# A change to a kernel

A Trainium2 kernel in raw Bass. Each change is traced through the code before it is run; then its result is given, and at the end why.

## The inputs

The reference program's inputs, by name, type and shape:

~~~text
L0_attn_u: float32 [2, 2048, 512]
L0_attn_W_in: float32 [1160, 512]
L0_attn_conv_w: float32 [640, 1, 4]
L0_attn_conv_b: float32 [640]
L0_attn_W_out: float32 [512, 512]
L0_attn_A_log: float32 [8]
L0_attn_D_param: float32 [8]
L0_attn_dt_bias: float32 [8]
L0_ffn_W_up: float32 [2048, 512]
L0_ffn_W_gate: float32 [2048, 512]
L0_ffn_W_down: float32 [512, 2048]
~~~

## The kernel

This version passes the check below. Parts that the changes do not touch are left out, as marked.

~~~python
from contextlib import ExitStack
import concourse.bass as bass
from concourse import mybir
F32 = mybir.dt.float32
F16 = mybir.dt.float16
F8 = mybir.dt.float8e4
ALU = mybir.AluOpType
ACT = mybir.ActivationFunctionType
AX = mybir.AxisListType
P = 128
B, L, D, E = 2, 2048, 512, 2048
H, N, HD = 8, 64, 64
KD, KE = D // P, E // P
TG = 512
CH = TG // P
NG = B * L // TG
# ... lines 17 to 22 left out
XS = 2.0 ** 9
HS = 2.0 ** -5
HT, HE, HK = TG // 2, D // 2, KE // 2
AS = 2.0 ** 7
A_MIN = -200.0
def macaron_kernel(nc, u, w_up, w_gate, w_down, w_in, w_out, conv_w, conv_b, head_par, out):
# ... lines 29 to 37 left out
    with top:
        xa = sb(top, "xa", [P, 3, CH, D])
        spare = sb(top, "spare", [P, 20 * D])
        ws = spare[:, 0:4096].bitcast(F8).rearrange("p (s k e) -> p s k e", s=4, k=2)
        s_done = sem(top, "s_done")
# ... lines 43 to 46 left out
        wd = sb(top, "wd", [P, 7, HK, HE], F8)
# ... lines 48 to 55 left out
        tern_done = sem(top, "tern_done")
        out_scale = sb(top, "out_scale", [P, 1])
# ... lines 58 to 68 left out
        behind = late[:, KD * E - 4 * HT:]
# ... lines 70 to 72 left out
        def after(n):
            return n + 1
        def start_counts(eng, counting, head_start=()):
# ... lines 76 to 81 left out
        def ffn_part(tag, first):
            ctx = ExitStack()
            with ctx:
# ... lines 85 to 95 left out
                tr_both = ps(ctx, tag + "tr_ps", [P, 2 * TG])
                tr_ps = [tr_both[:, TG * i:TG * (i + 1)] for i in range(2)]
                NC = 1
# ... lines 99 to 103 left out
                tst = spare[:, 8704:9728].rearrange("p (o d) -> p o d", o=4)
# ... lines 105 to 109 left out
                ug_done = sem(ctx, tag + "ug_done")
                sil_done = sem(ctx, tag + "sil_done")
                hid_done = sems(ctx, tag + "hid_done", 2)
# ... lines 113 to 116 left out
                down_done = sem(ctx, tag + "down_done")
# ... lines 118 to 128 left out
                ln_step = sem(ctx, tag + "ln_step")
                rh_done = sem(ctx, tag + "rh_done")
                rl_done = sem(ctx, tag + "rl_done")
                st_turned = sem(ctx, tag + "st_turned")
                if first:
                    ones = sb(ctx, "ones", [P, P])
                    raw_u = spare[:, 0:16 * D]
                    flat_hi, flat_lo = (v[:, :, :, :].rearrange("p k s t -> p (k s t)") for v in (hhi, hlo))
# ... lines 137 to 145 stand in the diff
                    half = sb(ctx, "half", [P, 3])
                    nhalf = sb(ctx, "nhalf", [P, 3])
                    rscale = sb(ctx, "rscale", [P, 1])
                    prod = sb(ctx, "prod", [P, 2])
# ... lines 150 to 159 left out
                    up_done = sem(ctx, "up_done")
# ... lines 161 to 163 left out
                    t_done = sem(ctx, "t_done")
# ... lines 165 to 173 left out
                def raw_q(w, q):
                    if w == 2:
                        return raw_d[q]
                    at = q if w == 0 else 3 - q
                    return (raw_u, raw_g)[w][:, at * 2048:(at + 1) * 2048]
                TERNARY = ([(0, 0, 0, P), (0, 2, 0, P), (0, 0, P, 256), (0, 2, P, 256), (0, 0, 256, 512)]
                           + [(1, 0, 0, P), (1, 2, 0, P), (1, 0, P, 256), (1, 2, P, 256)]
# ... lines 181 to 188 stand in the diff
                SIGNED = [n for n in range(N_TERN) if n not in OWN]
                def sign_at(n):
                    return SIGNED.index(n)
                def pieces_after(i):
                    n = T_EARLY + sum(T_AFTER[:i])
                    return range(n, n + T_AFTER[i])
                def piece(n):
                    w, q, e0, e1 = TERNARY[n]
                    src = raw_q(w, q).rearrange("p (k e) -> p k e", k=4)[:, :, e0:e1]
                    if w < 2:
                        dst = (wu, wg)[w][:, :, q * 512 + e0:q * 512 + e1]
                    elif (q // 2, e0) == (0, HE):
                        dst = b12[:, 4 * q:4 * q + 4, :]
                    else:
                        dst = wd[:, {(0, 0): 0, (1, 0): 1, (1, HE): 2}[q // 2, e0], 4 * (q % 2):4 * (q % 2) + 4, :]
# ... lines 204 to 210 stand in the diff
                def scale_bank(w):
                    return gate_ps[1][:, 0:PARTIAL[1]] if w == 1 else down_ps[:, 0:PARTIAL[w]]
# ... lines 213 to 218 left out
                def two(ap):
                    return ap.rearrange("p (a t) -> p a t", a=2)
# ... lines 221 to 224 left out
                T_ORDER = ("P5", "P7", "P6", "P4")
# ... lines 226 to 250 left out
                def sums_of(g, p):
                    return sums[p % 2 if g >= NC else 0]
                def sum_parts(g, p):
                    A12, A11, A22, A21 = (h[:, p % 2, k, :] for k in range(4))
                    return A11, A12, A21, A22, [sums_of(g, p)[:, k, :] for k in range(4)]
                def pair_sums_start(eng, ops, g, p):
# ... lines 257 to 264 stand in the diff
                            eng.wait_ge(hlo_done[1], after(HK // 2 * g))
                    elif p:
                        eng.wait_ge(hlo_done[(p - 1) % 2], after(HK // 2 * g + (p - 1) // 2 + 1))
                    else:
                        eng.wait_ge(hlo_done[1], after(HK // 2 * g))
                    ops.tensor_tensor(S1, A21, A22, ALU.add).then_inc(sum_step, 1)
                    ops.tensor_tensor(S3, A11, A21, ALU.subtract).then_inc(sum_step, 1)
                def pair_sums_end(eng, ops, g, p):
                    n = 4 * (HK * g + p)
                    A11, A12, A21, A22, (S1, S2, S3, S4) = sum_parts(g, p)
                    eng.wait_ge(sum_step, after(n + 1))
                    ops.tensor_tensor(S2, S1, A11, ALU.subtract).then_inc(sum_step, 1)
                    eng.wait_ge(sum_step, after(n + 3))
                    ops.tensor_tensor(S4, A12, S2, ALU.subtract).then_inc(sum_step, 1)
                def pair_sums(eng, ops, g, p):
                    pair_sums_start(eng, ops, g, p)
                    pair_sums_end(eng, ops, g, p)
                with nc.Block() as block:
# ... lines 283 to 289 stand in the diff
                            sp.sem_inc(sp_free, 1)
                            for dst, src in zip(xst, rows[g % 2]):
                                sp.dma_start_transpose(dst.rearrange("p (n t) -> p n t", t=P),
                                                       src.rearrange("p c o d -> p (c o d)")).then_inc(st_turned, 16)
                        def load(g, src, at):
                            sp.dma_start(xa[:, slot(g), :, :], src[:, CH * at:CH * at + CH, :]).then_inc(x_in, 16)
                        def store(g):
                            sp.wait_ge(res_done, res_at(g, STEPS[-1]))
                            sp.dma_start(out_v[:, CH * g:CH * g + CH, :], xa[:, slot(g), :, :]).then_inc(x_out, 16)
                        if first:
                            load(0, u_v, 0)
                            for w in (0, 1, 2):
                                for q in range(4):
                                    if (w, q) == (2, 1):
                                        sp.wait_ge(tr_done, after(KD))
                                    sp.dma_start(raw_q(w, q), raws[w][0][:, q * 2048:(q + 1) * 2048])\
                                      .then_inc(raw_in[4 * w + q], 16)
                            sp.wait_ge(x_in, 16)
                            load(1, u_v, 1)
                            sp.wait_ge(tern_done, N_TERN)
                            load(2, u_v, 2)
                        else:
                            load(2, out_v, 2)
                            sp.wait_ge(chunks_out, 16 * CH * NG)
                            load(1, out_v, 1)
                        for g in range(NG):
                            if NC <= g + 1 < NG:
# ... lines 317 to 323 stand in the diff
                            if g < NG - 1:
                                sp.wait_ge(x_out, 16 * (g + 1))
                            if g + 3 < NG + first:
                                load(g + 3, *((u_v, g + 3) if first and g + 3 < NG else (out_v, (g + 3) % NG)))
                        if not first:
                            sp.wait_ge(x_out, 16 * NG)
                    @block.gpsimd
                    def _(pool):
# ... lines 332 to 340 left out
                        def inv_std(g):
                            pool.wait_ge(var_done, after(g + 1))
                            nc.gpsimd.tensor_tensor(rstd[:, :], var[:, :], neg_half[:, :], ALU.pow)\
                              .then_inc(rstd_done, 1)
                        def low_parts(g, p, part, src_sums):
                            pool.wait_ge(hhi_done, after(2 * (HK * g + p) + part + 1))
                            n = at_first(p)
                            for a, b, src in (((0, n, h[:, p % 2, 0:n, :]),), ((n, 3, h[:, p % 2, n:3, :]), (3, 7, src_sums)))[part]:
# ... lines 349 to 372 stand in the diff
                                    inv_std(1)
                                    pool.wait_ge(tern_done, 2 + AT_DOWN[0])
                                for n in range(2):
                                    pool.wait_ge(hhi_done, after(2 * p + n + 1))
# ... lines 377 to 392 stand in the diff
                                if p == 2:
                                    inv_std(g + 1)
                                low_parts(g, p, 0, sums[0])
# ... lines 396 to 413 stand in the diff
                            seven(g, g + 2)
                        seven(NG - 2, None)
                        seven(NG - 1, NG if first else None)
                    @block.scalar
                    def _(act):
# ... lines 419 to 425 stand in the diff
                            nc.scalar.activation(flat_hi[:, at:at + n], raw_q(w, q)[:, 0:n], ACT.Abs,
                                                 accum_out=wsum[:, w, q:q + 1]).then_inc(abs_done, 1)
                        def high_part(k):
                            act.wait_ge(tr_done, after(k + 1))
                            nc.scalar.activation(xhi[:, k], by_tile(first_tr(k)[:, :]), ACT.Copy, scale=XS)\
                              .then_inc(xhi_done, 1)
                        def sign(n):
                            w, m, src, dst = piece(n)
                            j = sign_at(n)
                            if j == 0:
                                for i in range(2):
                                    act.wait_ge(xlo_done[i], after(1))
                            elif j == 1:
                                act.wait_ge(sil_done, after(4))
                            else:
                                act.wait_ge(tern_done, 1 + SIGNED[j - 2])
                            act.wait_ge(sc_done, HALF_AT[w])
                            nc.scalar.activation(m, src, ACT.Sign, bias=half[:, w:w + 1]).then_inc(sign_done, 1)
                        def copy_transposed(k):
                            act.wait_ge(tr_done, after(KD + k + 1))
                            nc.scalar.activation(xnt[:, k, :], tr_ps[k % 2][:, :], ACT.Copy).then_inc(xlo_done[k % 2], 1)
                        def rows_high(g, c):
                            n = 2 * (g - NC) + c
                            if g - 2 >= NC:
# ... lines 450 to 463 stand in the diff
                            else:
                                act.wait_ge(ug_done, after(KE * g + i + 1))
                            act.wait_ge(hlo_done[i // 2 % 2], after(HK // 2 * g + i // 4))
                            nc.scalar.activation(halves(i, i // 2 % 2), two(acc), ACT.Silu,
                                                 scale=silu_scale[:, 0:1]).then_inc(sil_done, 1)
                        if first:
# ... lines 470 to 476 left out
                            abs_sum(0, 3, 1024)
                            high_part(2)
                            high_part(3)
                            for q in range(3):
# ... lines 481 to 487 stand in the diff
                            nc.scalar.activation(hhi[:, p, 0:4, :], h[:, p % 2, :, :], ACT.Copy).then_inc(hhi_done, 2)
                        def hid_high(g, p):
                            for half in range(2):
                                act.wait_ge(hid_done[half], after(HK * g + p + 1))
                            n = at_first(p)
                            nc.scalar.activation(hhi[:, p, 0:n, :], h[:, p % 2, 0:n, :], ACT.Copy).then_inc(hhi_done, 1)
                            if n < 3:
                                nc.scalar.activation(hhi[:, p, n:3, :], h[:, p % 2, n:3, :], ACT.Copy)
                        def sums_high(g, p):
                            act.wait_ge(sum_step, after(4 * (HK * g + p) + 4))
                            nc.scalar.activation(hhi[:, p, 3:7, :], sums_of(g, p), ACT.Copy).then_inc(hhi_done, 1)
                        def direct_group():
                            for i in range(3):
                                silu(0, i)
                            sign(T_EARLY - 4)
                            silu(0, 3)
# ... lines 504 to 520 stand in the diff
                                rows_high(2, c)
                        def group(g):
                            for i in range(KE):
# ... lines 524 to 533 left out
                        def up_first(g, p):
                            act.wait_ge(p_done, product_at(g, "P2", p))
                            act.wait_ge(hlo_done[p % 2], after(HK // 2 * g + p // 2))
                            nc.scalar.activation(h[:, p % 2, 0:2, :], two(A_ps[p % 2][:, :]), ACT.Silu,
                                                 scale=silu_scale[:, 0:1]).then_inc(sil_done, 1)
                        def up_second(g, p):
                            act.wait_ge(p_done, product_at(g, "P3", p))
                            nc.scalar.activation(h[:, p % 2, 2:4, :], two(B_ps[:, :]), ACT.Silu,
                                                 scale=silu_scale[:, 0:1]).then_inc(sil_done, 1)
# ... lines 543 to 557 left out
                        def seven(g):
                            copy_p1(g, 0)
                            for p in range(HK):
                                if p == 0:
                                    copy_p5(g, 0)
                                    copy_u2(g, 0)
                                up_first(g, p)
                                if p:
                                    copy_u2(g, p)
                                if p:
                                    hid_high(g, p - 1)
                                    sums_high(g, p - 1)
                                up_second(g, p)
                                if p < HK - 1:
                                    copy_p1(g, p + 1)
                                    copy_p5(g, p + 1)
                            hid_high(g, HK - 1)
                            sums_high(g, HK - 1)
                            if g + 2 < NG:
                                for c in range(2):
                                    rows_high(g + 2, c)
                            if first and g == NG - 1:
                                for k in range(KD):
                                    copy_transposed(k)
# ... lines 582 to 588 left out
                    def _(dve):
# ... lines 590 to 592 left out
                        def stats(g, c):
                            if c == 0:
                                dve.wait_ge(x_in, 16 * (g + 1) if first else 16 * max(g, 2))
                            nc.vector.bn_stats(stat[:, c, :], xa[:, slot(g), c, :]).then_inc(stat_done, 1)
# ... lines 597 to 606 left out
                        def normalize(g, dst):
                            dve.wait_ge(rstd_done, after(g + 1))
                            for c in range(CH):
                                last = normal(g, c, dst[:, c, :])
                            last.then_inc(xn_done, 1)
                        def rows_start(g, c):
# ... lines 613 to 619 stand in the diff
                            normal(g, c, tr_ps[0][:, :]).then_inc(ln_step, 1)
                            normal(g, c + 2, spare[:, 8704:9216]).then_inc(ln_step, 1)
                        def rows_sums(g, c):
                            n = 6 * (2 * (g - NC) + c)
                            B12, B22, T2, T4 = (tst[:, i, :] for i in range(4))
                            B11, B21, T1, T3 = (tr_ps[i][:, a:a + HE] for i in range(2) for a in (0, HE))
                            if first and n == 0:
                                dve.wait_ge(tern_done, N_TERN)
                            dve.wait_ge(ln_step, after(n + 2))
                            nc.vector.tensor_tensor(T1, B12, B11, ALU.subtract).then_inc(ln_step, 1)
                            nc.vector.tensor_tensor(T3, B22, B12, ALU.subtract).then_inc(ln_step, 1)
                            dve.wait_ge(ln_step, after(n + 3))
                            nc.vector.tensor_tensor(T2, B22, T1, ALU.subtract).then_inc(ln_step, 1)
# ... lines 633 to 643 stand in the diff
                            dve.wait_ge(xhi_done, after(k + 1))
                            nc.vector.scalar_tensor_tensor(xlo[:, k], by_tile(first_tr(k)[:, :]), XS, xhi[:, k],
# ... lines 646 to 652 stand in the diff
                                                           ALU.mult, ALU.mult).then_inc(hid_done[i % 2], 1)
                        def add_product(g, name):
                            j = ORDER.index(name)
                            dve.wait_ge(down_done, down_at(g, name))
                            for n, (row, column) in enumerate(PRODUCT[name][2]):
                                if n == 0 and j:
                                    dve.wait_ge(res_done, res_at(g, STEPS[j - 1]))
                                dst = xa[:, slot(g), 2 * row:2 * row + 2, HE * column:HE * (column + 1)]
                                src = bank(name).rearrange("p (m d) -> p m d", m=2)
# ... lines 662 to 665 left out
                        def add_products(g, ln):
                            for name in ORDER:
# ... lines 668 to 670 left out
                                elif ln is not None and ln < NG:
                                    for do, c in STEPS_OF.get(name, ()):
                                        do(ln, c)
                            if g == NG - 2:
                                dve.sem_inc(rl_done, 2)
                        def direct_group(between):
# ... lines 677 to 688 stand in the diff
                                if i == KE - 2:
                                    rows_start(1, 0)
                                    rows_sums(1, 0)
# ... lines 692 to 708 stand in the diff
                            add_tile(3)
                        def add_tile(t):
                            done = (0, 1, 2, STEPS[2], STEPS[-1])
                            dve.wait_ge(down_done, down_tile(t))
                            if t:
                                dve.wait_ge(res_done, after(done[t]))
                            dst = xa[:, 0, t, :]
                            nc.vector.scalar_tensor_tensor(dst, down_ps[:, D * (t % 2):D * (t % 2 + 1)], out_scale[:, 0:1],
                                                           dst, ALU.mult, ALU.add).then_inc(res_done, done[t + 1] - done[t])
# ... lines 718 to 753 left out
                        def hidden_first(g, p):
                            dve.wait_ge(p_done, product_at(g, "P4", p))
                            dve.wait_ge(sil_done, after(KE * g + 2 * p + 1))
                            at = h[:, p % 2, 0:2, :]
                            nc.vector.scalar_tensor_tensor(at, at, hid_scale[:, 0:1], two(C_ps[:, :]), ALU.mult, ALU.mult)\
                              .then_inc(hid_done[0], 1)
                        def seven(g):
                            ln = g + 2 if g + 2 < NG else NG if first and g == NG - 1 else None
                            for p in range(HK):
                                if p:
                                    pair_sums(dve, nc.vector, g, p - 1)
                                up_sum(g, p)
                                gate_sum(g, p)
                                if ln is not None and p in (3, 4):
                                    stats(ln, 2 * p - 6)
                                    stats(ln, 2 * p - 5)
                                if ln is not None and p == 5:
                                    variance(ln)
                                hidden_second(g, p)
                                hidden_first(g, p)
                            pair_sums(dve, nc.vector, g, HK - 1)
                            add_products(g, ln)
# ... lines 776 to 783 left out
                        def step(ins):
                            steps[0] += 1
                            ins.then_inc(sc_done, 1)
                            dve.wait_ge(sc_done, steps[0])
                        def abs_half(w, q):
                            dve.wait_ge(raw_in[4 * w + q], 16)
                            at = 4 if (w, q) != (0, 3) else 5
                            nc.vector.tensor_reduce(wsum[:, w, at:at + 1], raw_q(w, q)[:, 1024:2048], AX.X, ALU.add,
                                                    apply_absolute_value=True).then_inc(abs_half_done, 1)
                        def abs_whole(w, q):
                            dve.wait_ge(raw_in[4 * w + q], 16)
                            nc.vector.tensor_reduce(wsum[:, w, q:q + 1], raw_q(w, q), AX.X, ALU.add,
                                                    apply_absolute_value=True).then_inc(abs_half_done, 1)
                        def weight_scale(w):
# ... lines 798 to 804 stand in the diff
                                                        ALU.mult, ALU.add).then_inc(sc_done, 1)
                            dve.wait_ge(sc_done, steps[0])
                        def whole_scale(w):
                            step(nc.vector.tensor_scalar(scale[:, w:w + 1], total[:, w:w + 1], 1.0 / (D * E), Q_EPS,
                                                         ALU.mult, ALU.add))
                        def mask(n):
                            w, m, src, dst = piece(n)
                            nc.vector.tensor_scalar(m, src, nhalf[:, w:w + 1], None, ALU.is_lt).then_inc(mask_done, 1)
                        def combine(n):
                            w, m, src, dst = piece(n)
                            if w == 2 and TERNARY[n][1:3] == (0, HE):
                                dve.wait_ge(tern_done, n)
                            if n in OWN:
                                dve.wait_ge(mask_done, OWN.index(n) + 1)
                            else:
                                dve.wait_ge(sign_done, sign_at(n) + 1)
                            nc.vector.scalar_tensor_tensor(dst, src, half[:, w:w + 1], m, ALU.is_gt,
# ... lines 822 to 837 stand in the diff
                            abs_half(0, 3)
                            low_part(1)
                            weight_scale(0)
                            for n in range(2):
                                mask(n)
# ... lines 843 to 865 left out
                    def _(pe):
                        start_counts(pe, [ug_done, down_done, p_done]
                                     + ([tr_done] if first else []), done_before)
                        def transposes(n, k):
# ... lines 870 to 876 left out
                            to = tr_ps[k % 2] if n else first_tr(k)
# ... lines 878 to 881 left out
                        def up_gate(g, i):
                            pe.wait_ge(hid_done[i % 2], after(HK * g + i // 2))
                            pe.sem_inc(pe_free, 1)
                            up_or_gate(i, 0)
                            up_or_gate(i, 1).then_inc(ug_done, 1)
                        def up_or_gate(i, which, k0=0, k1=KD, acc=None):
                            e, w = block_of(i), (wu, wg)[which]
                            if acc is None:
                                acc = (up_ps, gate_ps)[which][i % 2][:, :]
                            if first:
                                pe.wait_ge(tern_done, 1 + max(n for n, (v, q, e0, e1) in enumerate(TERNARY)
                                                              if v == which and q == e // 4 and e0 <= e % 4 * P < e1))
                            for k in range(k0, k1):
                                for part in (xhi, xlo):
                                    last = nc.tensor.matmul(acc, w[:, k, e * P:(e + 1) * P], part[:, k],
                                                            start=(k == 0 and part is xhi),
                                                            stop=(k == KD - 1 and part is xlo))
                            return last
                        def product(g, name, m, p0=0, p1=HK):
                            weight, kind, _ = PRODUCT[name]
                            j = ORDER.index(name)
                            if m == 0 and p0 == 0:
                                if BANK[j] == 2:
                                    pe.wait_ge(sil_done, after(KE * (g + 1) - 1))
# ... lines 906 to 913 left out
                                    pe.wait_ge(hlo_done[p % 2], after(HK // 2 * g + p // 2 + 1))
                            pe.sem_inc(pe_free, 1)
# ... lines 916 to 922 stand in the diff
                                    last = nc.tensor.matmul(at, part[:, p, kind, m * P:(m + 1) * P], wd[:, weight, p, :],
                                                            start=(p == 0 and part is hhi and (m == 0 or name != "P3")),
                                                            stop=(p == HK - 1 and part is hlo), skip_group_check=(name == "P3"))
                            if m == 1 and p1 == HK:
                                last.then_inc(down_done, 1)
# ... lines 928 to 940 left out
                        def down_tile_of(t, p0, p1):
# ... lines 942 to 948 left out
                            for p in range(p0, p1):
                                for upper in range(2):
                                    kind = 2 * (t // 2) + 1 - upper
                                    for part in (hhi, hlo):
                                        for j in range(2):
                                            w = (b12 if j else wd[:, 0, :, :], wd[:, 2 if j else 1, :, :])[upper]
                                            at = D * (t % 2) + HE * j
# ... lines 956 to 959 left out
                                                                    skip_group_check=True)
                            if p1 == HK:
# ... lines 962 to 968 stand in the diff
                            for t in range(2):
                                down_tile_of(t, HK - 2, HK)
# ... lines 971 to 1016 left out
                        def seven(g):
                            FILL = 5
                            if first:
                                pe.wait_ge(s_done, 8)
                            p1(g, 0)
                            p1(g, 1)
                            p5(g, 0)
                            for p in range(HK):
                                p6(g, p)
                                if p == 0:
                                    p2(g, 0)
                                elif p < HK - 1:
                                    p1(g, p + 1)
                                else:
                                    product(g, "P2", 0, 0, FILL - 1)
                                if first and p == HK // 2:
                                    pe.wait_ge(s_done, 16)
                                p7(g, p)
                                p3(g, p)
                                if p < HK - 1:
                                    p5(g, p + 1)
                                else:
                                    product(g, "P2", 0, FILL - 1, FILL)
                                p4(g, p)
                                if p < HK - 1:
                                    p2(g, p + 1)
                            down(g, FILL)
                        if first:
                            pe.wait_ge(const_done, 3)
                        if first:
                            def weight_sum(w):
                                pe.wait_ge(abs_done, (4, 8, 11)[w])
                                pe.wait_ge(abs_half_done, 2 + w)
# ... lines 1050 to 1057 stand in the diff
                            weight_sum(0)
                            for k in range(KD):
                                pe.wait_ge(xlo_done[k % 2], after(k // 2 + 1))
                                last = up_or_gate(0, 0, k, k + 1)
                            last.then_inc(up_done, 1)
                            up_or_gate(1, 0).then_inc(up_done, 1)
                            up_or_gate(2, 0, acc=first_up(2)).then_inc(up_done, 1)
                            up_or_gate(3, 0, 0, KD // 2, first_up(3))
                            weight_sum(1)
                            up_or_gate(3, 0, KD // 2, KD, first_up(3)).then_inc(up_done, 1)
                            pe.wait_ge(sil_done, after(1))
                            up_or_gate(4, 0).then_inc(up_done, 1)
# ... lines 1070 to 1262 left out
                        def mask(out, src, base, step, mult):
                            return nc.gpsimd.affine_select(out=out, in_=src, compare_op=ALU.is_ge, fill=0.0, base=base,
                                                           pattern=[[step, P]], channel_multiplier=mult)
# ... lines 1266 to 1276 left out
                        def inv_std(f):
                            pool.wait_ge(var_done, after(order(f) + 1))
                            nc.gpsimd.tensor_tensor(rstd[:, :], var[:, :], neg_half[:, :], ALU.pow).then_inc(rstd_done, 1)
# ... lines 1280 to 1439 left out
                        def stats(f):
                            dve.wait_ge(x_in, 16 * order(f))
                            for c in range(CH):
                                nc.vector.bn_stats(stat[:, c, :], xa[:, 2, c, :]).then_inc(stat_done, 1)
# ... lines 1444 to 1487 left out
                            def step(ins):
                                count[0] += 1
                                ins.then_inc(sp_step, 1)
                                dve.wait_ge(sp_step, after(SP_STEPS * n + count[0]))
# ... lines 1492 to 1839 left out
~~~

## The check

Each version is built for the chip and then run in the instruction-level simulator with its race detector on. The run must end, and the outputs must be finite and agree with the reference within bounds. A version can fail by a data race, a semaphore race, a deadlock, NaN or inf, wrong values, a read of memory that it has not written, or a refusal by the build. The simulator fills memory that was never written with NaN and refuses most reads of bytes that still belong to an earlier tile.

## Change 1, to the kernel above

~~~diff
--- before.py
+++ after.py
@@ -137,9 +137,8 @@
                     raw_d = [flat_lo[:, 5 * 7 * HT:5 * 7 * HT + 4096].bitcast(F32), xn[:, :, :].rearrange("p c d -> p (c d)"),
                              spare[:, 16 * D:20 * D], xa[:, 2, :, :].rearrange("p c d -> p (c d)")]
                     masks = [flat_hi[:, 49 * HT:49 * HT + 1024], flat_lo[:, 51 * HT:51 * HT + 1024]]
-                    b12 = behind[:, 0:HK * HE // 4].bitcast(F8).rearrange("p (k d) -> p k d", k=HK)
+                    b12 = wd[:, 3, :, :]
                     raw_g = late[:, :]
-                    own_masks = [spare[:, 4096 + 512 * i:4096 + 512 * (i + 1)].bitcast(F16) for i in range(2)]
                     wsum = sb(ctx, "wsum", [P, 3, 6])
                     total = sb(ctx, "total", [P, 3])
                     scale = sb(ctx, "scale", [P, 3])
@@ -181,8 +180,8 @@
                            + [(0, 2, 256, 512), (1, 0, 256, 512), (1, 2, 256, 512)]
                            + [(w, q, n, n + 256) for n in (0, 256) for q in (1, 3) for w in (0, 1)]
                            + [(2, q, n, n + HE) for q in range(4) for n in (0, HE)])
-                N_TERN, T_EARLY, T_AFTER = len(TERNARY), 9, (1, 1, 1, 1, 1, 2, 1, 2, 1, 2, 2, 2, 1, 1, 0, 0)
-                OWN = [n for n, (w, q, e0, e1) in enumerate(TERNARY) if n < 5 or (w == 2 and e0 and q % 2 == 0)]
+                N_TERN, T_EARLY, T_AFTER = len(TERNARY), 9, (1, 1, 1, 1, 1, 1, 1, 2, 1, 1, 2, 2, 2, 2, 0, 0)
+                OWN = range(5)
                 PARTIAL = (6, 5, 4)
                 SILU_AT, HALF_AT = 5, (2, 9, 12)
                 AT_DOWN = [n for n, (w, *_) in enumerate(TERNARY) if w == 2]
@@ -204,7 +203,7 @@
                     if n not in OWN:
                         m = (tr_both, down_ps)[sign_at(n) % 2]
                     else:
-                        m = (masks if w < 2 else own_masks)[OWN.index(n) % 2]
+                        m = masks[n % 2]
                     return w, m[:, 0:4 * (e1 - e0)].rearrange("p (k e) -> p k e", k=4), src, dst
                 def first_tr(k):
                     return (*tr_ps, *gate_ps)[k]
@@ -257,8 +256,6 @@
                     A11, A12, A21, A22, (S1, S2, S3, S4) = sum_parts(g, p)
                     for half in range(2):
                         eng.wait_ge(hid_done[half], after(HK * g + p + 1))
-                    if first and (g, p) == (1, 0):
-                        eng.wait_ge(t_done, 2)
                     if g >= NC:
                         eng.wait_ge(hlo_done[p % 2], after(HK // 2 * g + p // 2))
                         if p == 0:
@@ -283,7 +280,7 @@
                     @block.sync
                     def _(sp):
                         def turn_sums(g):
-                            sp.wait_ge(rh_done, after(2 * (g - NC) + 2))
+                            sp.wait_ge(rh_done, after(6 * (g - NC) + 6))
                             sp.wait_ge(rl_done, after(2 * (g - NC) + 2))
                             if g > NC:
                                 sp.wait_ge(p_done, product_at(g - 1, "P4", HK - 1))
@@ -317,7 +314,7 @@
                                 turn_sums(g + 1)
                             if first and g + 1 == NG - 1:
                                 sp.wait_ge(st_turned, 32 * (NG - NC))
-                                sp.wait_ge(t_done, 4)
+                                sp.wait_ge(t_done, 16)
                                 for dst, src in late_loads:
                                     sp.dma_start(dst, src[:, :]).then_inc(late_in, 16)
                             store(g)
@@ -349,24 +346,29 @@
                                 if a < b:
                                     last = nc.gpsimd.tensor_tensor(hlo[:, p, a:b, :], src, hhi[:, p, a:b, :], ALU.subtract)
                             last.then_inc((hla_done, hlo_done)[part][p % 2], 1)
-                        def t_sums():
+                        def t_sums(a, b):
                             B11, B21, B22, T4, T1, T2, T3 = (wd[:, i, :, :] for i in range(7))
-                            pool.wait_ge(tern_done, N_TERN)
-                            for dst, a, b in ((T1, b12, B11), (T3, B22, b12), (T2, B22, T1), (T4, B21, T2)):
-                                if dst is T4 or dst is T2:
-                                    pool.wait_ge(t_done, 3 if dst is T4 else 1)
-                                nc.gpsimd.tensor_tensor(dst, a, b, ALU.subtract, saturate=False).then_inc(t_done, 1)
+                            for n in range(a, b):
+                                dst, x, y = ((T1, b12, B11), (T3, B22, b12), (T2, B22, T1), (T4, B21, T2))[n // 4]
+                                if n in (8, 12):
+                                    pool.wait_ge(t_done, 4 if n == 8 else 12)
+                                if n == 12:
+                                    pool.wait_ge(down_done, after(7))
+                                at = slice(n % 4 * 2, n % 4 * 2 + 2)
+                                nc.gpsimd.tensor_tensor(dst[:, at, :], x[:, at, :], y[:, at, :], ALU.subtract, saturate=False)\
+                                  .then_inc(t_done, 1)
                         def s_sum(i):
                             which, n = i % 8 // 2, i // 8 + i % 2 * 2
                             at = slice(n * E // 4, (n + 1) * E // 4)
                             S1, S2, S3, S4 = (ws[:, k, :, at] for k in range(4))
                             A11, A12, A21, A22 = wu[:, 0:2, at], wu[:, 2:4, at], wg[:, 0:2, at], wg[:, 2:4, at]
-                            if which > 1:
-                                pool.wait_ge(s_done, i - (3 if which == 2 else 1))
-                            dst, a, b, op = ((S1, A21, A22, ALU.add), (S3, A11, A21, ALU.subtract),
-                                             (S2, S1, A11, ALU.subtract), (S4, A12, S2, ALU.subtract))[which]
+                            if i in (0, 4, 8):
+                                pool.wait_ge(tern_done, {0: 12, 4: 17, 8: 20}[i])
+                            if which % 2:
+                                pool.wait_ge(s_done, i - (1 if which == 1 else 3))
+                            dst, a, b, op = ((S1, A21, A22, ALU.add), (S2, S1, A11, ALU.subtract),
+                                             (S3, A11, A21, ALU.subtract), (S4, A12, S2, ALU.subtract))[which]
                             nc.gpsimd.tensor_tensor(dst, a, b, op, saturate=False).then_inc(s_done, 1)
-                        S_EARLY = 12
                         def direct_group():
                             for p in range(HK):
                                 if p == 5:
@@ -377,16 +379,11 @@
                                     nc.gpsimd.tensor_tensor(hlo[:, p, 2 * n:2 * n + 2, :], h[:, p % 2, 2 * n:2 * n + 2, :],
                                                             hhi[:, p, 2 * n:2 * n + 2, :], ALU.subtract)\
                                       .then_inc((hla_done, hlo_done)[n][p % 2], 1)
-                                if p == 3:
-                                    pool.wait_ge(tern_done, AT_DOWN[0])
-                                for i in {3: (0, 1), 4: (2,), 5: (3,)}.get(p, ()):
+                                for i in {1: (0, 1, 2), 2: (3,), 3: (4, 5), 4: (6, 7), 5: (8, 9), 6: (10,)}.get(p, ()):
                                     s_sum(i)
-                            for i in range(4, 8):
-                                if i == 7:
-                                    inv_std(2)
-                                s_sum(i)
-                            t_sums()
-                            for i in range(8, S_EARLY):
+                            inv_std(2)
+                            pool.wait_ge(rl_done, after(4))
+                            for i in range(11, 16):
                                 s_sum(i)
                         def group(g):
                             for p in range(HK):
@@ -396,18 +393,18 @@
                                 low_parts(g, p, 1, sums[0])
                                 if p == HK - 1:
                                     inv_std(g + 2)
-                        def seven(g, ln, between={}):
+                        def seven(g, ln, between=()):
                             for p in range(HK):
                                 low_parts(g, p, 0, sums[p % 2])
                                 low_parts(g, p, 1, sums[p % 2])
                                 if p == 5 and ln is not None:
                                     inv_std(ln)
-                                for i in between.get(p, ()):
-                                    s_sum(i)
+                                for i in between[p:p + 1]:
+                                    t_sums(*i)
                         if first:
                             inv_std(0)
                             direct_group()
-                            seven(1, 3, {0: (12, 13), 1: (14, 15)})
+                            seven(1, 3, ((0, 3), (3, 6), (6, 9), (9, 12), (12, 16)))
                         else:
                             group(0)
                         with pool.Fori(NC + first, NG - 2) as g:
@@ -419,7 +416,7 @@
                         start_counts(act, [sil_done, hhi_done, u1_done, u2_done, c5_done, rh_done]
                                      + ([xhi_done] if first else []), done_before)
                         def abs_sum(w, q, n=2048):
-                            at = (q if w < 2 else 3) * 2048
+                            at = q * 2048 if w < 2 else 6 * 7 * HT
                             act.wait_ge(raw_in[4 * w + q], 16)
                             if w:
                                 act.wait_ge(abs_done, 4 * (w - 1) + q + 1 if w < 2 else 4 * w + max(q - 1, 0))
@@ -450,14 +447,14 @@
                                 act.wait_ge(st_turned, 32 * (g - 1 - NC))
                             if first and g < NC + 2 and c == 0:
                                 act.wait_ge(tern_done, N_TERN)
-                            act.wait_ge(ln_step, after(6 * n + 6))
                             to = rows[g % 2][0][:, c, :, :]
-                            nc.scalar.activation(to[:, 0:2, :], two(tr_ps[0][:, :]), ACT.Copy, scale=XS)
-                            nc.scalar.activation(to[:, 2:4, :], two(tr_ps[1][:, :]), ACT.Copy, scale=XS)
-                            nc.scalar.activation(to[:, 4:7, :], tst[:, 1:4, :], ACT.Copy, scale=XS).then_inc(rh_done, 1)
+                            for dst, src, step in ((to[:, 0:2, :], two(tr_ps[0][:, :]), 1), (to[:, 2:4, :], two(tr_ps[1][:, :]), 4),
+                                                   (to[:, 4:7, :], tst[:, 1:4, :], 6)):
+                                act.wait_ge(ln_step, after(6 * n + step))
+                                nc.scalar.activation(dst, src, ACT.Copy, scale=XS).then_inc(rh_done, 1)
                         def silu(g, i):
                             acc = up_ps[i % 2][:, :]
-                            if first and i < 5 and g == 0:
+                            if first:
                                 act.wait_ge(up_done, i + 1)
                                 act.wait_ge(sc_done, SILU_AT)
                                 acc = first_up(i)
@@ -481,7 +478,7 @@
                                 abs_sum(1, q)
                             abs_sum(1, 3, 1024)
                         def hid_high_direct(p):
-                            if p == 3:
+                            if p == 6:
                                 act.wait_ge(abs_done, 11)
                             for i in range(2):
                                 act.wait_ge(hid_done[i], after(p + 1))
@@ -504,17 +501,15 @@
                             for n in range(T_EARLY - 3, T_EARLY):
                                 sign(n)
                             for i in range(KE):
-                                if i == KE - 1:
-                                    rows_high(1, 0)
                                 if i > 3:
                                     silu(0, i)
                                 if i and i % 2 == 0:
                                     hid_high_direct(i // 2 - 1)
                                 for n in pieces_after(i):
-                                    if n not in OWN:
-                                        sign(n)
-                                if i in (1, 5, 7):
-                                    abs_sum(2, {1: 0, 5: 2, 7: 3}[i])
+                                    sign(n)
+                                if i in (4, 6, 8):
+                                    abs_sum(2, {4: 0, 6: 2, 8: 3}[i])
+                            rows_high(1, 0)
                             hid_high_direct(HK - 1)
                             rows_high(1, 1)
                             for c in range(2):
@@ -613,7 +608,7 @@
                             n = 2 * (g - NC) + c
                             dve.wait_ge(rstd_done, after(g + 1))
                             if n:
-                                dve.wait_ge(rh_done, after(n))
+                                dve.wait_ge(rh_done, after(3 * n))
                                 dve.wait_ge(rl_done, after(n))
                             elif first:
                                 dve.wait_ge(tern_done, N_TERN)
@@ -633,11 +628,11 @@
                             dve.wait_ge(ln_step, after(n + 5))
                             nc.vector.tensor_tensor(T4, B21, T2, ALU.subtract).then_inc(ln_step, 1)
                         def rows_low(g, c):
-                            dve.wait_ge(rh_done, after(2 * (g - NC) + c + 1))
                             hi, lo = (rows[g % 2][i][:, c, :, :] for i in range(2))
-                            for to, src, of in ((lo[:, 0:2, :], two(tr_ps[0][:, :]), hi[:, 0:2, :]),
-                                                (lo[:, 2:4, :], two(tr_ps[1][:, :]), hi[:, 2:4, :]),
-                                                (lo[:, 4:7, :], tst[:, 1:4, :], hi[:, 4:7, :])):
+                            for n, (to, src, of) in enumerate(((lo[:, 0:2, :], two(tr_ps[0][:, :]), hi[:, 0:2, :]),
+                                                               (lo[:, 2:4, :], two(tr_ps[1][:, :]), hi[:, 2:4, :]),
+                                                               (lo[:, 4:7, :], tst[:, 1:4, :], hi[:, 4:7, :]))):
+                                dve.wait_ge(rh_done, after(3 * (2 * (g - NC) + c) + n + 1))
                                 last = nc.vector.scalar_tensor_tensor(to, src, XS, of, ALU.mult, ALU.subtract)
                             last.then_inc(rl_done, 1)
                         def low_part(k):
@@ -646,7 +641,7 @@
                                                            ALU.mult, ALU.subtract).then_inc(xlo_done[k % 2], 1)
                         def hidden(g, i):
                             dve.wait_ge(sil_done, after(KE * g + i + 1))
-                            if first and i < 5 and g == 0:
+                            if first:
                                 dve.wait_ge(ug_done, after(i + 1))
                             at = halves(i, i // 2 % 2)
                             nc.vector.scalar_tensor_tensor(at, at, hid_scale[:, 0:1], two(gate_ps[i % 2][:, :]),
@@ -677,12 +672,12 @@
                             for i in range(KE):
                                 hidden(0, i)
                                 between(i)
-                                if i == 4:
+                                if i in (4, 5):
+                                    stats(1, 2 * i - 8)
+                                    stats(1, 2 * i - 7)
+                                if i == 6:
                                     abs_whole(2, 1)
-                                if i in (6, 8):
-                                    stats(1, i - 6)
-                                    stats(1, i - 5)
-                                if i == 10:
+                                if i == 8:
                                     dve.wait_ge(stat_done, after(2 * CH))
                                     dve.wait_ge(sil_done, after(i + 1))
                                     variance(1)
@@ -692,17 +687,19 @@
                             rows_low(1, 0)
                             rows_start(1, 1)
                             rows_sums(1, 1)
+                            rows_low(1, 1)
                             for c in range(CH):
                                 stats(2, c)
-                            rows_low(1, 1)
                             dve.wait_ge(stat_done, after(3 * CH))
+                            dve.wait_ge(rl_done, after(2))
                             variance(2)
+                            out_scales()
                             add_tile(0)
                             add_tile(1)
                             rows_start(2, 0)
                             rows_sums(2, 0)
+                            rows_low(2, 0)
                             add_tile(2)
-                            rows_low(2, 0)
                             rows_start(2, 1)
                             rows_sums(2, 1)
                             rows_low(2, 1)
@@ -798,7 +795,7 @@
                             dve.wait_ge(sum_done, w + 1)
                             step(nc.vector.tensor_reduce(total[:, w:w + 1], scale_bank(w), AX.X, ALU.add))
                             for dst, by in ((half, 0.5), (nhalf, -0.5)):
-                                if w == 1 and dst is nhalf:
+                                if w and dst is nhalf:
                                     continue
                                 steps[0] += 1
                                 nc.vector.tensor_scalar(dst[:, w:w + 1], total[:, w:w + 1], by / (D * E), by * Q_EPS,
@@ -822,16 +819,15 @@
                                                            ALU.subtract if n in OWN else ALU.min, saturate=False)\
                               .then_inc(tern_done, 1)
                         def last_weights(e):
-                            if e == 9:
+                            if e == 10:
                                 weight_scale(2)
-                                whole_scale(2)
-                                step(nc.vector.tensor_tensor(prod[:, 0:1], scale[:, 0:1], scale[:, 1:2], ALU.mult))
-                                step(nc.vector.tensor_tensor(prod[:, 1:2], prod[:, 0:1], scale[:, 2:3], ALU.mult))
-                                step(nc.vector.tensor_scalar(out_scale[:, :], prod[:, 1:2], 0.5 / HS, None, ALU.mult))
                             for n in pieces_after(e):
-                                if n in OWN:
-                                    mask(n)
                                 combine(n)
+                        def out_scales():
+                            whole_scale(2)
+                            step(nc.vector.tensor_tensor(prod[:, 0:1], scale[:, 0:1], scale[:, 1:2], ALU.mult))
+                            step(nc.vector.tensor_tensor(prod[:, 1:2], prod[:, 0:1], scale[:, 2:3], ALU.mult))
+                            step(nc.vector.tensor_scalar(out_scale[:, :], prod[:, 1:2], 0.5 / HS, None, ALU.mult))
                         if first:
                             abs_half(0, 2)
                             low_part(0)
@@ -916,7 +912,7 @@
                             if first and m == 0 and p0 == 0:
                                 pe.wait_ge(tern_done, N_TERN)
                                 if name in T_ORDER:
-                                    pe.wait_ge(t_done, 1 + T_ORDER.index(name))
+                                    pe.wait_ge(t_done, 4 + 4 * T_ORDER.index(name))
                             at = bank(name)[:, m * HE:(m + 1) * HE]
                             for p in range(p0, p1):
                                 for part in (hhi, hlo):
@@ -962,7 +958,10 @@
                                 last.then_inc(down_done, 1 if t < CH - 1 else 7 - t)
                         def direct_group(between):
                             for i in range(5, KE):
-                                up_gate(0, i)
+                                pe.wait_ge(sil_done, after(i - 1))
+                                up_or_gate(i, 0).then_inc(up_done, 1)
+                                pe.wait_ge(hid_done[i % 2], after(i // 2))
+                                up_or_gate(i, 1).then_inc(ug_done, 1)
                                 between(i)
                             for t in range(2):
                                 down_tile_of(t, 0, HK - 2)
@@ -1050,8 +1049,8 @@
                                 nc.tensor.matmul(scale_bank(w), ones[:, :], wsum[:, w, 0:PARTIAL[w]],
                                                  start=True, stop=True).then_inc(sum_done, 1)
                             def last_sum(i):
-                                if i == 9:
-                                    pe.wait_ge(tern_done, pieces_after(8)[-1])
+                                if i == 10:
+                                    pe.wait_ge(tern_done, 1 + pieces_after(8)[-1])
                                     weight_sum(2)
                             for k in range(KD):
                                 transposes(0, k)
~~~

### Trace

1. Hunks in order.
 - `b12` moves from `behind` (in `late`) to `wd[:, 3]`; `own_masks` goes.
 - `T_AFTER` is respaced and `OWN` shrinks to `range(5)`; `masks[n % 2]`.
 - The `t_done` wait in `pair_sums_start` goes.
 - `turn_sums` waits on `rh_done` by sixes; `late_loads` wait for `t_done` 16.
 - `t_sums` becomes 16 slices; `s_sum` is reordered with `tern_done` waits; Pool order in `direct_group` and `seven` changes.
 - `abs_sum` scratch for w = 2 moves to `6 * 7 * HT`.
 - `rows_high` gets three waits and three `rh_done` increments; `silu` and `hidden` take the `first` branch for every i; the `abs_done` wait moves to p = 6; w = 2 sums run at i = 4, 6, 8.
 - `rows_start` and `rows_low` wait by threes; `stats`, `variance`, `out_scales` and `rows_low` move on Vector.
 - `nhalf` is skipped for w = 2; `weight_scale(2)` runs at 10.
 - PE: `t_done` 4 + 4·index; up and gate are split in `direct_group`; `last_sum` at 10.

2. Piece counts. Seven ones, then 2, 1, 1, 2, 2, 2, 2, 0, 0 add to 19; 9 + 19 = 28. TERNARY holds 5 + 4 + 3 + 8 + 8 = 28. After Vector's i = 0 `tern_done` is 10, after i = 2 it is 12, i = 7 gives 18, i = 9 gives 20, i = 10 gives 22, i = 13 gives 28. `AT_DOWN[0]` is 20. `OWN.index` works on a range, and masks 0 and 1 alternate as before for n < 5.

3. Does w = 2 still need `nhalf`? Only `mask(n)` reads it, and `last_weights` no longer calls `mask`. All w = 2 pieces are signed: min(is_gt, sign) yields 1, 0 or −1. Mask for n = 20 is `sign_at` 15, so `down_ps`; n = 19 is 14, so `tr_both`; n = 18 is 13, `down_ps`. The PE writes `scale_bank(2)` in `down_ps` after `tern_done` 1 + 18 = 19, so piece 18 has been consumed. Sign 20 waits for `sc_done` 12, which is the `half` step after the reduce that reads the bank. The steps before 12 are unchanged; `out_scales` comes later.

4. Can i = 10 lock up? Scalar's sign(20) needs Vector's `weight_scale(2)`, which needs PE's `weight_sum(2)`: `abs_done` 11 (4 + 4 + 3, the last at Scalar i = 8) and `abs_half_done` 4 (`abs_whole(2, 1)` at i = 6). PE reaches it after gate 10, which needs hidden 8. Nothing there needs a later item.

5. Scratch of `abs_sum(2, q)`: elements 10752 to 12799 of `flat_hi`. `masks[0]` is 12544 to 13567, an overlap of 256. Its last reader is combine(4); sign with j = 2 waits for `tern_done` 1 + 5 = 6 on Scalar before i = 4, so the read is over. hhi block 6 spans 10752 to 12543, and `if p == 6: act.wait_ge(abs_done, 11)` closes that; block 7 follows on the same engine past the same wait. Blocks 0 to 3 hold w = 1 scratch, and an early w = 1 sign waited for `sc_done` 9, which follows `abs_done` 8. Closed.

6. `s_sum`. The names are now S1, S2, S3, S4. i = 2 (S2, quarter 0) waits `s_done` 1, i = 3 waits 2; i = 6 (S4, quarter 0) waits 3, so S2 from i = 2 is done; i = 10 waits 9; i = 15 waits 12, and i = 11 made S2 of quarter 3. Sources of quarters 0 and 2 are pieces 0 to 11: wait 12. Quarters 1 and 3 are pieces 12 to 19: wait 20. S1 and S2 fill words 0 to 2047 of `spare`, raw (0, 0), finished by 12. S3 and S4 fill 2048 to 4095, raw (0, 1), whose last piece is n = 16: wait 17 is exact.

7. Does Pool block the loop? Pool p = 1 waits for 12, from Vector i = 2. p = 3 waits for 17, from i = 7; silu 8 needs `hlo_done[0]` 3, that is p = 2, already past. p = 5 waits for 22, from i = 10; silu 14 is the first that needs p = 5, and silu 12 needs p = 4. No cycle. Afterwards `inv_std(2)` needs `variance(2)`, and `rl_done` `after(4)` needs `rows_low(2, 1)`; Vector gets there through `add_tile(0..2)`, for which Pool has already given all eight low parts. PE's `s_done` 8 is satisfied by i = 0..10, and 16 by i = 11..15.

8. `b12` and T4 share `wd[:, 3]`. T1 (n 0..3) and T3 (4..7) read `b12`; T2 is 8..11; T4 is 12..15. n = 12 waits `t_done` 12, so both readers have finished. The direct down matmuls also read `b12`: `down_done` increments are 1, 1, 1, 4, so `after(7)` = 8 comes only when tile 3 is complete. No product in group 1 needs B12, provided the weights follow the seven names. n = 8 waits 4, all of T1. PE waits 4, 8, 12, 16 for P5, P7, P6, P4, matching T1, T3, T2, T4. The tuple gives 3, 3, 3, 3, 4 slices after p = 0..4. The old `tern_done` wait is covered: `rl_done` 5 follows Vector's own wait for N_TERN.

9. The removed `t_done` wait in `pair_sums_start` guarded `b12` inside `late`; `b12` no longer lives there.

10. PE split. `up_done` has five early increments and one per i ≥ 5; silu(i) waits i + 1. up(i) waits `sil_done` `after(i - 1)`, silus 0..i−2 complete, which frees `up_ps[i % 2]`. gate(5) waits `hid_done[1]` 3, hidden 1 and 3 done. hidden waits for `ug_done`. `first_up(i)` for i ≥ 5 must give `up_ps[i % 2]`; its body is left out. The other uses of `pe_free` are left out too.

11. Row counters. `rh_done` rises 3 per (g, c): start waits 3n, the turn 6(g − NC) + 6, low 3n + 1, 3n + 2, 3n + 3. ln_step: 1 is `tr_ps[0]`, 2 is `tst[0:2]`, 3 and 4 are T1 and T3 in `tr_ps[1]`, 5 T2, 6 T4. Waits 1, 4, 6 cover exactly what each activation reads, and later writes of T1 and T3 go to the other bank. No write overlaps a read.

12. Reads against reads: after step 1 Scalar copies `tr_ps[0]` while Vector's T1 reads B11 there; after step 4 Scalar reads `tr_ps[1]` while T2 reads T1. The Trainium skill's PSUM page says that two engines reading one bank and quadrant at once collide on the chip. The earlier wait for step 6 kept them apart. Nothing orders these pairs now. Whether the race detector counts two reads is not shown; as a memory ordering fault there is no writer in the pair.

13. Vector moves. `variance(1)` at i = 8 follows stats at i = 4 and 5; Pool uses it at p = 5. `variance(2)` follows `rl_done` `after(2)`, so mean and rstd of group 1 have been read. `out_scales` precedes `add_tile(0)`, its first reader. `rows_low(1, 0)` waits for `rows_high(1, 0)`, now after Scalar's loop, which needs nothing from it.

14. Weighing. Counts, aliases and cycles close. The riskiest new write is T4 over `b12`, closed by `pool.wait_ge(down_done, after(7))` and `t_done` 12. The open risk is the shared-bank reads of step 12, then `first_up`. The forecast is a pass, with a bank conflict as the alternative.

Verdict before the run: it passes the check (chance of passing: 66 in 100).

### Result

The version failed with a data race.

~~~text
PsumBankConflict: PSUM bank conflict (core 0): DVE READ(f1_tr_ps) and the earlier Activation READ(f1_tr_ps) both use PSUM bank 6, partitions 0-31, and nothing orders them: the earlier instruction is Activation instruction #63 and engine DVE is only synchronized with Activation instructions through #60.
Prior Instruction I-662 : ACT Activation wait:S[f1_ln_step]>=2 out=[dt.float16@late_set+7168:[[16384, 128], [1, 512]]] in=[dt.float32@f1_tr_ps_set:[[1024, 128], [1, 512]], 0, 512, 0] func=ActivationFunctionType.Copy  update:S[f1_rh_done]++1
Current Instruction I-2054 : DVE TensorTensor wait:S[f1_ln_step]>=3 out=[dt.float32@f1_tr_ps_set+512:[[1024, 128], [1, 256]]] in=[dt.float32@spare_set+8704:[[10240, 128], [1, 256]], dt.float32@f1_tr_ps_set:[[1024, 128], [1, 256]]] op=AluOpType.subtract  update:S[f1_ln_step]++1
~~~

## Trying a fix

Step 12 names this fault. Activation #63 (`f1_ln_step` >= 2) and DVE I-2054 (>= 3, T1) both read bank 6; the step's T2 pair repeats it in the other bank. Copying `tr_ps[1]` after step 5, then `tr_ps[0]` after step 6, with `rows_low` following that order, separates them.

~~~diff
--- before.py
+++ after.py
@@ -449,5 +449,5 @@
                                 act.wait_ge(tern_done, N_TERN)
                             to = rows[g % 2][0][:, c, :, :]
-                            for dst, src, step in ((to[:, 0:2, :], two(tr_ps[0][:, :]), 1), (to[:, 2:4, :], two(tr_ps[1][:, :]), 4),
+                            for dst, src, step in ((to[:, 2:4, :], two(tr_ps[1][:, :]), 5), (to[:, 0:2, :], two(tr_ps[0][:, :]), 6),
                                                    (to[:, 4:7, :], tst[:, 1:4, :], 6)):
                                 act.wait_ge(ln_step, after(6 * n + step))
@@ -630,6 +630,6 @@
                         def rows_low(g, c):
                             hi, lo = (rows[g % 2][i][:, c, :, :] for i in range(2))
-                            for n, (to, src, of) in enumerate(((lo[:, 0:2, :], two(tr_ps[0][:, :]), hi[:, 0:2, :]),
-                                                               (lo[:, 2:4, :], two(tr_ps[1][:, :]), hi[:, 2:4, :]),
+                            for n, (to, src, of) in enumerate(((lo[:, 2:4, :], two(tr_ps[1][:, :]), hi[:, 2:4, :]),
+                                                               (lo[:, 0:2, :], two(tr_ps[0][:, :]), hi[:, 0:2, :]),
                                                                (lo[:, 4:7, :], tst[:, 1:4, :], hi[:, 4:7, :]))):
                                 dve.wait_ge(rh_done, after(3 * (2 * (g - NC) + c) + n + 1))
~~~

After step 5 Vector has only T4 left, which reads `tr_ps[0]` and writes `spare`, so Scalar may read `tr_ps[1]`; step 6 then frees `tr_ps[0]`. `rows_low` still trails each copy by one `rh_done` count, in the new order, so the two engines stay in different banks. Counts and totals do not change, and no wait forms a cycle. The remaining risk is a later fault that this stop hid, in the Pool slices or in the left-out lines. Chance of passing: 77 in 100.

The patched version passed the check.

The run confirms that the patched order passes; it was not run on a chip. The patch cures the fault by order: all three pairs that shared a bank are now separated. It gives up the copies at steps 1 and 4, but keeps the three waits and counts and lets the first copy run beside T4. The forecast's "Vector has only T4 left" holds among the sums only; `rows_low` follows.

## Why change 1 failed

The rule, from the Trainium skill's PSUM page: two engines may not use one bank and quadrant at once, even to read. Before the change `act.wait_ge(ln_step, after(6 * n + 6))` held Scalar back until all four sums were done, and Vector's low reads waited for `rh_done`.

By the same page a chip would be harmed when the two reads overlap: error status 1004 and mostly wrong data for colliding readers. Whether they overlap in time here was not run.

The trace in hindsight. Step 12 found the pair and then set it aside with "as a memory ordering fault there is no writer in the pair". It left open whether the check counts two reads, although the PSUM page it cited includes reads against reads; the result shows that the check does. Step 14 ranked this below a pass, which is where the forecast was lost.

Step 12 left out a third pair: T4's read of B21 in `tr_ps[0]` against the first copy, which nothing orders either. Step 11's "No write overlaps a read" is true, by bank as well as by address, but it says nothing of two reads, which the rule also forbids.

To carry over. When one late wait is split so that Scalar starts reading PSUM earlier, list every access by Vector or TensorE to the same bank and quadrant that may still come, and require an order for each pair, reads against reads included.
